# Fused attention, int8 linear and two post-layernorms as one hand-synchronised five-engine pipeline over four batches

A Trainium2 kernel in raw Bass, reviewed for correctness before it was run.

## The reference

~~~python
import numpy as np
import jax
import jax.numpy as jnp
def _softmax(x, axis=-1):
    return jax.nn.softmax(x, axis=axis)
def _gelu(x):
    return jax.nn.gelu(x, approximate=True)
def _silu(x):
    return jax.nn.silu(x)
def _sigmoid(x):
    return jax.nn.sigmoid(x)
def _layernorm(x, axis=-1, eps=1e-05):
    m = jnp.mean(x, axis=axis, keepdims=True)
    v = jnp.var(x, axis=axis, keepdims=True)
    return (x - m) / jnp.sqrt(v + eps)
def _scatter_add(tgt, idx, src, axis=0):
    return tgt.at[idx].add(src)
def _segment_sum(src, seg, n):
    return jax.ops.segment_sum(src, seg, n)
kernel_name = 'mk_seq_postln_d1_jaxref_r8_76947e'
def setup_inputs(seed: int=0):
    np.random.seed(seed)
    _w = jnp.asarray
    def _L0_attn_setup():
        import jax, jax.numpy as jnp
        import numpy as np
        B, T, HID = (2, 256, 256)
        H, HKV = (16, 4)
        D = HID // H
        G = H // HKV
        ROPE_BASE = 1000000.0
        DTYPE = jnp.bfloat16
        def rotate_half(x):
            half = x.shape[-1] // 2
            return jnp.concatenate([-x[..., half:], x[..., :half]], axis=-1)
        key = jax.random.key(seed)
        ks = jax.random.split(key, 8)
        s = 0.02
        return {'x': jax.random.normal(ks[0], (B, T, HID), dtype=DTYPE), 'Wq': (jax.random.normal(ks[1], (HID, H * D), dtype=jnp.float32) * s).astype(DTYPE), 'bq': jnp.zeros((H * D,), dtype=DTYPE), 'Wk': (jax.random.normal(ks[2], (HID, HKV * D), dtype=jnp.float32) * s).astype(DTYPE), 'bk': jnp.zeros((HKV * D,), dtype=DTYPE), 'Wv': (jax.random.normal(ks[3], (HID, HKV * D), dtype=jnp.float32) * s).astype(DTYPE), 'bv': jnp.zeros((HKV * D,), dtype=DTYPE), 'Wo': (jax.random.normal(ks[4], (H * D, HID), dtype=jnp.float32) * s).astype(DTYPE)}
    _L0_attn_in = _L0_attn_setup()
    def _L0_ffn_setup():
        import jax, jax.numpy as jnp
        import numpy as np
        EPS = 1e-07
        def per_token_quant_int8(x, eps=EPS):
            absmax = jnp.max(jnp.abs(x), axis=-1, keepdims=True)
            scale = jnp.maximum(absmax, eps) / 127.0
            q = jnp.clip(jnp.round(x / scale), -128, 127).astype(jnp.int8)
            return (q, scale)
        key = jax.random.key(seed)
        k1, k2, k3, k4 = jax.random.split(key, 4)
        B, S, IN, OUT = (4, 512, 256, 256)
        x = jax.random.normal(k1, (B, S, IN), dtype=jnp.float32)
        weight = jax.random.randint(k2, (OUT, IN), -127, 128, dtype=jnp.int32).astype(jnp.int8)
        w_scale = jax.random.uniform(k3, (OUT, 1), dtype=jnp.float32) * 0.01 + 0.0001
        bias = jax.random.normal(k4, (OUT,), dtype=jnp.float32)
        return {'x': x, 'weight': weight, 'w_scale': w_scale, 'bias': bias}
    _L0_ffn_in = _L0_ffn_setup()
    _d = {'L0_attn_x': _L0_attn_in['x'], 'L0_attn_Wq': _L0_attn_in['Wq'], 'L0_attn_bq': _L0_attn_in['bq'], 'L0_attn_Wk': _L0_attn_in['Wk'], 'L0_attn_bk': _L0_attn_in['bk'], 'L0_attn_Wv': _L0_attn_in['Wv'], 'L0_attn_bv': _L0_attn_in['bv'], 'L0_attn_Wo': _L0_attn_in['Wo'], 'L0_ffn_weight': _L0_ffn_in['weight'], 'L0_ffn_w_scale': _L0_ffn_in['w_scale'], 'L0_ffn_bias': _L0_ffn_in['bias']}
    _x0 = _d['L0_attn_x']
    _d['L0_attn_x'] = jax.random.normal(jax.random.fold_in(jax.random.key(seed), 1), (4, 512, 256), dtype=_x0.dtype)
    del _x0
    return _d
def reference(L0_attn_x, L0_attn_Wq, L0_attn_bq, L0_attn_Wk, L0_attn_bk, L0_attn_Wv, L0_attn_bv, L0_attn_Wo, L0_ffn_weight, L0_ffn_w_scale, L0_ffn_bias):
    def _L0_attn_ref(x, Wq, bq, Wk, bk, Wv, bv, Wo):
        import jax, jax.numpy as jnp
        import numpy as np
        B, T, HID = (2, 256, 256)
        H, HKV = (16, 4)
        D = HID // H
        G = H // HKV
        ROPE_BASE = 1000000.0
        DTYPE = jnp.bfloat16
        def rotate_half(x):
            half = x.shape[-1] // 2
            return jnp.concatenate([-x[..., half:], x[..., :half]], axis=-1)
        b, t, _ = x.shape
        dt = x.dtype
        half = D // 2
        inv_freq = 1.0 / ROPE_BASE ** (jnp.arange(half, dtype=jnp.float32) / half)
        ang = jnp.outer(jnp.arange(t, dtype=jnp.float32), inv_freq)
        cos = jnp.concatenate([jnp.cos(ang), jnp.cos(ang)], axis=-1).astype(dt)[None, :, None, :]
        sin = jnp.concatenate([jnp.sin(ang), jnp.sin(ang)], axis=-1).astype(dt)[None, :, None, :]
        q = (x @ Wq + bq).reshape(b, t, H, D)
        k = (x @ Wk + bk).reshape(b, t, HKV, D)
        v = (x @ Wv + bv).reshape(b, t, HKV, D)
        q = q * cos + rotate_half(q) * sin
        k = k * cos + rotate_half(k) * sin
        qg = q.reshape(b, t, HKV, G, D)
        scale = D ** (-0.5)
        attn = jnp.einsum('bikgd,bjkd->bkgij', qg, k) * scale
        causal = jnp.tril(jnp.ones((t, t), dtype=bool))
        attn = jnp.where(causal, attn, jnp.finfo(dt).min)
        p = jax.nn.softmax(attn.astype(jnp.float32), axis=-1).astype(dt)
        out = jnp.einsum('bkgij,bjkd->bikgd', p, v).reshape(b, t, H * D)
        return out @ Wo
    def _L0_ffn_ref(x, weight, w_scale, bias):
        import jax, jax.numpy as jnp
        import numpy as np
        EPS = 1e-07
        def per_token_quant_int8(x, eps=EPS):
            absmax = jnp.max(jnp.abs(x), axis=-1, keepdims=True)
            scale = jnp.maximum(absmax, eps) / 127.0
            q = jnp.clip(jnp.round(x / scale), -128, 127).astype(jnp.int8)
            return (q, scale)
        q, in_scale = per_token_quant_int8(x)
        acc = jnp.einsum('bsk,nk->bsn', q, weight, preferred_element_type=jnp.int32)
        out = acc.astype(jnp.float32) * in_scale * w_scale[:, 0] + bias
        return out.astype(jnp.float16)
    x = L0_attn_x
    x = _layernorm(x + _L0_attn_ref(x, L0_attn_Wq, L0_attn_bq, L0_attn_Wk, L0_attn_bk, L0_attn_Wv, L0_attn_bv, L0_attn_Wo), axis=-1)
    x = _layernorm(x + _L0_ffn_ref(x, L0_ffn_weight, L0_ffn_w_scale, L0_ffn_bias), axis=-1)
    return x
_drawn_inputs = setup_inputs
def setup_inputs(seed=0):
    import zlib
    import numpy as np
    out = dict(_drawn_inputs(seed))
    spreads = {'L0_attn_bq': (0.0, 0.8), 'L0_attn_bk': (0.0, 0.8), 'L0_attn_bv': (0.0, 0.1)}
    factors = {'L0_attn_Wq': 8.0, 'L0_attn_Wk': 8.0, 'L0_attn_Wv': 3.987}
    for name, (base, spread) in spreads.items():
        noise = np.random.default_rng([zlib.crc32(name.encode()), seed]).standard_normal(out[name].shape)
        drawn = base * np.exp(spread * noise) if base else spread * noise
        out[name] = jnp.asarray(drawn.astype(out[name].dtype))
    for name, factor in factors.items():
        out[name] = (out[name] * factor).astype(out[name].dtype)
    return out
~~~

## The kernel

A first version; none has passed the check yet.

The kernel runs the whole layer on one core. It does the QKV projection with rotary embedding, causal grouped-query attention, the output projection and layernorm, then the per-token int8 linear and a second layernorm. A front pass finds each query's score maximum and places its negative, split into a high and a low bf16 row, beside the query vectors, so the score matmul yields shifted scores ready for `Exp`. One shared step list drives every engine, so batch n's front work overlaps batch n-1's attention and the dense tail. Semaphore targets are computed from unit, tile and pair numbers.

~~~python
import concourse.bass as bass
from concourse import mybir
from contextlib import ExitStack
BATCH, SEQ, HID = 4, 512, 256
HEADS, GROUPS, DH = 16, 4, 16
GH = HEADS // GROUPS
TOK = 128
TILES = SEQ // TOK
SUB = 32
SUBS = TOK // SUB
QKH = GROUPS * (GH + 1)
QKC = QKH * DH
VC = GROUPS * DH
KC = HID // 128
ROWS = 32
DA = DH + 2
VA = DH + 1
SCALE = DH ** -0.5
NEG = -3.3895313892515355e38
LN_EPS = 1e-5
Q_EPS = 1e-7
ROUND = 12582912.0
PAIRS = TILES // 2
C_IDENT, C_MASK, C_SEL, C_TRI, C_COS, C_SIN = 0, 128, 640, 768, 832, 832 + TILES * DH
C_ALL = C_SIN + TILES * DH
SCORE_RING, FRONT_RING, PROB_RING = 2, 3, 4
PV_LAG = 2
def score_units():
    return [(i, j, g) for i in range(TILES) for j in range(i + 1) for g in range(GROUPS)]
def front_units(i):
    out = []
    for t in range(0, SUBS, 2):
        wide = SUB * (i * SUBS + t + 2)
        if 2 * wide <= 512:
            out += [(t, 2, wide, g) for g in range(GROUPS)]
        else:
            out += [(t + a, 1, wide - SUB + SUB * a, g) for a in range(2) for g in range(GROUPS)]
    return out
UNITS = score_units()
NU = len(UNITS)
FRONTS = [front_units(i) for i in range(TILES)]
NF = sum(len(f) for f in FRONTS)
F_BASE = [sum(len(f) for f in FRONTS[:i]) for i in range(TILES)]
SIDE_FRONT = 3 * TILES
SIDE_PAIR = 4
DENSE = ["unmix", "mix", "norm1", "quant", "spread", "linear", "stats2", "norm2"]
SIDE_STEPS = {"project", "turn", "peak", "unmix", "mix", "spread", "linear"}
def section_steps(front, old_pair, back):
    slots = NU if back else NF
    todo = [[] for _ in range(slots + PV_LAG + 4)]
    if back:
        for i in range(1, TILES):
            todo[3 * i - 2].append(("hand", i))
    if front:
        for i in range(TILES):
            todo[3 * i + 1].append(("project", i))
            todo[3 * i + 2].append(("rotate", i))
            todo[3 * i + 3].append(("turn", i))
        n = 0
        for i in range(TILES):
            for m in range(len(FRONTS[i])):
                at = max(4 + n * (slots - 4) // NF, 3 * i + 4)
                todo[at].append(("max", i, m))
                n += 1
            todo[at + 1].append(("peak", i))
    if old_pair:
        for c, name in enumerate(DENSE):
            todo[2 * c + 1].append((name, PAIRS - 1))
    if back:
        done = max(k for k, u in enumerate(UNITS) if u[0] == 1) + PV_LAG + 1
        for c, name in enumerate(DENSE):
            todo[done + 2 * c].append((name, 0))
    steps = [("hand", 0)] if back else []
    for s, more in enumerate(todo):
        if back and s < NU:
            steps.append(("score", s))
        steps += more
        if back and 0 <= s - PV_LAG < NU:
            steps.append(("weigh", s - PV_LAG))
    return steps
def constants():
    import numpy as np
    table = np.zeros((128, C_ALL), np.float32)
    p = np.arange(128)
    table[:, C_IDENT:C_IDENT + 128] = np.eye(128)
    column = np.arange(512)
    token = column // 128 * SUB + column % SUB
    table[:, C_MASK:C_MASK + 512] = np.where(p[:, None] > token[None, :], NEG, 0.0)
    table[:, C_SEL:C_SEL + 128] = (p[:, None] % SUB == p[None, :] % SUB)
    table[:, C_TRI:C_TRI + SUB] = np.where(np.arange(SUB)[None, :] > p[:, None] % SUB, NEG, 0.0)
    table[:, C_TRI + SUB:C_TRI + 2 * SUB] = NEG
    half = DH // 2
    inv_freq = (np.float32(1.0) / np.float32(1000000.0) ** (np.arange(half, dtype=np.float32) / np.float32(half)))
    angle = np.outer(np.arange(SEQ, dtype=np.float32), inv_freq.astype(np.float32)).astype(np.float32)
    cos = np.concatenate([np.cos(angle), np.cos(angle)], axis=1)
    sin = np.concatenate([-np.sin(angle), np.sin(angle)], axis=1)
    table[:, C_COS:C_COS + TILES * DH] = cos.reshape(TILES, TOK, DH).transpose(1, 0, 2).reshape(TOK, -1)
    table[:, C_SIN:C_SIN + TILES * DH] = sin.reshape(TILES, TOK, DH).transpose(1, 0, 2).reshape(TOK, -1)
    return table
def build(nc, x, xT, Wq, bq, Wk, bk, Wv, bv, Wo, wT, w_scale, bias, table, out):
    fp32, bf16, fp16, int8, int32 = (
        mybir.dt.float32, mybir.dt.bfloat16, mybir.dt.float16, mybir.dt.int8, mybir.dt.int32)
    ALU, ACT, AX = mybir.AluOpType, mybir.ActivationFunctionType, mybir.AxisListType
    ctx = ExitStack()
    with ctx:
        def sb(name, shape, dt):
            return ctx.enter_context(nc.sbuf_tensor(name, shape, dt))
        def pb(name):
            return ctx.enter_context(nc.psum_tensor(name, [128, 512], fp32))
        def sem(name):
            return ctx.enter_context(nc.semaphore(name))
        tab = sb("tab", [128, C_ALL], bf16)
        ident = tab[:, C_IDENT:C_IDENT + 128]
        causal = tab[:, C_MASK:C_MASK + 512]
        sel = tab[:, C_SEL:C_SEL + 128]
        tri = tab[:, C_TRI:C_TRI + 2 * SUB]
        cosr = tab[:, C_COS:C_COS + TILES * DH].rearrange("p (i d) -> p i d", d=DH)
        sinr = tab[:, C_SIN:C_SIN + TILES * DH].rearrange("p (i d) -> p i d", d=DH)
        wqkv = sb("wqkv", [128, KC, QKC + VC], bf16)
        bqkv = sb("bqkv", [1, QKC + VC], bf16)
        ones = sb("ones", [1, 128], bf16)
        wo = sb("wo", [128, KC, HID], bf16)
        w8 = sb("w8", [128, KC, HID // 4], int32)
        wf = sb("wf", [128, KC, HID], bf16)
        wsc = sb("wsc", [128, HID], fp32)
        bfc = sb("bfc", [128, 2, HID], fp32)
        mhalf = sb("mhalf", [128, 2], fp32)
        xt = sb("xt", [128, KC, BATCH * SEQ], bf16)
        xres = sb("xres", [128, BATCH * TILES, HID], bf16)
        qkv = sb("qkv", [128, TILES, QKC + VC], bf16)
        rot1 = sb("rot1", [128, 2, QKC], bf16)
        rot2 = sb("rot2", [128, 2, QKC], bf16)
        roped = sb("roped", [128, 2, GH + 1, GROUPS, ROWS], bf16)
        qA = sb("qA", [128, TILES, 512], bf16)
        kA = sb("kA", [128, SEQ], bf16)
        nmax = sb("nmax", [128, TILES, GROUPS, SUBS], fp32)
        peak = sb("peak", [128, TILES, GROUPS, 2, SUBS], bf16)
        peakT = sb("peakT", [GROUPS * 2 * SUBS, TILES, 128], bf16)
        qB = sb("qB", [128, TILES, 512], bf16)
        kB = sb("kB", [128, SEQ], bf16)
        vB = sb("vB", [128, TILES, GROUPS, VA], bf16)
        prob = sb("prob", [128, PROB_RING, 512], bf16)
        rden = sb("rden", [128, HEADS], fp32)
        att = sb("att", [128, TILES, HID], bf16)
        attT = sb("attT", [128, 4, 128], bf16)
        h1 = sb("h1", [128, 2, HID], fp32)
        stat = sb("stat", [128, 2, 6], fp32)
        mom = sb("mom", [128, 2, 2], fp32)
        vare = sb("vare", [128, 2], fp32)
        rstd = sb("rstd", [128, 2], fp32)
        x1 = sb("x1", [128, 2, HID], bf16)
        amax = sb("amax", [128, 2], fp32)
        qsc = sb("qsc", [128, 2], bf16)
        qscf = sb("qscf", [128, 2], fp32)
        qrec = sb("qrec", [128, 2], fp32)
        ratio = sb("ratio", [128, 2, HID], bf16)
        q8 = sb("q8", [128, 2, HID], bf16)
        q8T = sb("q8T", [128, 4, 128], bf16)
        fo = sb("fo", [128, 2, HID], fp32)
        f16 = sb("f16", [128, 2, HID], fp16)
        h2 = sb("h2", [128, 2, HID], fp32)
        stat2 = sb("stat2", [128, 2, 6], fp32)
        mom2 = sb("mom2", [128, 2, 2], fp32)
        vare2 = sb("vare2", [128, 2], fp32)
        rstd2 = sb("rstd2", [128, 2], fp32)
        y = sb("y", [128, 2, HID], fp32)
        score_ps = [pb(f"score_ps{n}") for n in range(SCORE_RING)]
        front_ps = [pb(f"front_ps{n}") for n in range(FRONT_RING)]
        side_ps = [pb(f"side_ps{n}") for n in range(2)]
        mix_ps = pb("mix_ps")
        mixed = mix_ps[:, 0:HEADS * VA].rearrange("p (h c) -> p h c", c=VA)
        table_in, weights_in, wo_in, dense_in = sem("table_in"), sem("weights_in"), sem("wo_in"), sem("dense_in")
        xt0_in, xt_in, xres_in = sem("xt0_in"), sem("xt_in"), sem("xres_in")
        pool_set, ones_set = sem("pool_set"), sem("ones_set")
        rotated, roped_ok, turned, fronted, max_ok = (
            sem("rotated"), sem("roped_ok"), sem("turned"), sem("fronted"), sem("max_ok"))
        peak_ok, peak_in, handed = sem("peak_ok"), sem("peak_in"), sem("handed")
        scored, probs_ok, weighed, den_ok, att_ok = (
            sem("scored"), sem("probs_ok"), sem("weighed"), sem("den_ok"), sem("att_ok"))
        stat_ok, mom_ok, vare_ok, rstd_ok, x1_ok = (
            sem("stat_ok"), sem("mom_ok"), sem("vare_ok"), sem("rstd_ok"), sem("x1_ok"))
        amax_ok, qsc_ok, ratio_ok, q8_ok = sem("amax_ok"), sem("qsc_ok"), sem("ratio_ok"), sem("q8_ok")
        fo_ok, f16_ok, h2_ok = sem("fo_ok"), sem("f16_ok"), sem("h2_ok")
        stat2_ok, mom2_ok, vare2_ok, rstd2_ok, y_ok, stored = (
            sem("stat2_ok"), sem("mom2_ok"), sem("vare2_ok"), sem("rstd2_ok"), sem("y_ok"), sem("stored"))
        side_full = [sem(f"side_full{n}") for n in range(2)]
        side_free = [sem(f"side_free{n}") for n in range(2)]
        def need(eng, s, v):
            if not isinstance(v, int) or v > 0:
                eng.wait_ge(s, v)
        def settled(eng, s, v):
            eng.wait_ge(s, v)
        class Side:
            def __init__(self, before):
                self.n, self.before, self.used = 0, before, {}
            def take(self, step):
                if step[0] in SIDE_STEPS:
                    self.used[step] = self.n % 2, self.before + self.n // 2
                    self.n += 1
                return self.used.get(step)
            def filled(self, eng, step):
                bank, turn = self.used[step]
                eng.wait_ge(side_full[bank], turn + 1)
            def emptied(self, eng, step):
                bank, turn = self.used[step]
                eng.wait_ge(side_free[bank], turn + 1)
        def sections(eng, run):
            f, p, last = 3 * TILES // 2, 2, BATCH - 1
            run(section_steps(True, False, False), 0, None, Side(0))
            run(section_steps(True, False, True), 1, 0, Side(f))
            for b in range(1, last):
                run(section_steps(True, True, True), b + 1, b, Side((b - 1) * (f + 2 * p) + 2 * f + p))
            run(section_steps(False, True, True), None, last, Side((last - 1) * (f + 2 * p) + 2 * f + p))
            run([(name, PAIRS - 1) for name in DENSE], None, BATCH, Side((last - 1) * (f + 2 * p) + 2 * f + 3 * p))
        def pair_number(b, pair):
            return PAIRS * b + pair if pair < PAIRS - 1 else PAIRS * b - 1
        block = ctx.enter_context(nc.Block())
        @block.sync
        def _(sp):
            xT_v = xT.rearrange("(c p) t -> p c t", p=128)
            out_v = out.rearrange("b (n m p) d -> (b n) p m d", p=128, m=2)
            sp.dma_start(xt[:, :, 0:SEQ], xT_v[:, :, 0:SEQ]).then_inc(xt0_in, 16)
            for c in range(KC):
                dst = wqkv[:, c, 0:QKC].rearrange("p (g d) -> p g d", g=GROUPS)
                rows = slice(c * 128, (c + 1) * 128)
                sp.dma_start(dst[:, :, 0:GH * DH], Wq[rows, :].rearrange("p (g d) -> p g d", g=GROUPS)).then_inc(weights_in, 16)
                sp.dma_start(dst[:, :, GH * DH:], Wk[rows, :].rearrange("p (g d) -> p g d", g=GROUPS)).then_inc(weights_in, 16)
            sp.dma_start(wqkv[:, :, QKC:], Wv.rearrange("(c p) d -> p c d", p=128)).then_inc(weights_in, 16)
            brow = bqkv[:, 0:QKC].rearrange("p (g d) -> p g d", g=GROUPS)
            sp.dma_start(brow[:, :, 0:GH * DH], bq.rearrange("(a g d) -> a g d", a=1, g=GROUPS)).then_inc(weights_in, 16)
            sp.dma_start(brow[:, :, GH * DH:], bk.rearrange("(a g d) -> a g d", a=1, g=GROUPS)).then_inc(weights_in, 16)
            sp.dma_start(bqkv[:, QKC:], bv.rearrange("(a d) -> a d", a=1)).then_inc(weights_in, 16)
            sp.dma_start(xt[:, :, SEQ:], xT_v[:, :, SEQ:]).then_inc(xt_in, 16)
            sp.dma_start(xres[:, :, :], x.rearrange("(s p) d -> p s d", p=128)).then_inc(xres_in, 16)
            def run(steps, n, b, side):
                for step in steps:
                    side.take(step)
                    kind, i = step[0:2]
                    if kind == "peak":
                        side.emptied(sp, step)
                        for g in range(GROUPS):
                            sp.dma_start(qA[ROWS * g + DH:ROWS * g + DA, i, :].rearrange("a (t c) -> a t c", c=128),
                                         peakT[2 * SUBS * g:2 * SUBS * (g + 1), i, :]).then_inc(peak_in, 16)
                    elif kind == "norm2":
                        s = pair_number(b, i)
                        sp.wait_ge(y_ok, 2 * (s + 1))
                        sp.dma_start(out_v[s, :, :, :], y[:, :, :]).then_inc(stored, 16)
            sections(sp, run)
            sp.wait_ge(stored, 16 * BATCH * PAIRS)
        @block.gpsimd
        def _(pool):
            pool.memset(roped[:, :, :, :, :], 0.0).then_inc(pool_set, 1)
            pool.memset(vB[:, :, :, :], 1.0).then_inc(pool_set, 1)
            pool.memset(mhalf[:, :], -0.5).then_inc(pool_set, 1)
            pool.wait_ge(pool_set, 3)
            pool.memset(roped[:, :, GH, :, DH:DA], 1.0).then_inc(pool_set, 1)
            pool.wait_ge(pool_set, 4)
            def run(steps, n, b, side):
                for step in steps:
                    side.take(step)
                    kind, i = step[0:2]
                    if kind == "hand":
                        if i == 0:
                            need(pool, scored, NU * b)
                            need(pool, weighed, NU * b)
                        settled(pool, pool_set, 4)
                        pool.wait_ge(peak_in, (TILES * b + i + 1) * 16 * GROUPS)
                        pool.tensor_copy(kB[:, i * TOK:(i + 1) * TOK], kA[:, i * TOK:(i + 1) * TOK]).then_inc(handed, 1)
                        pool.tensor_copy(qB[:, i, :], qA[:, i, :]).then_inc(handed, 1)
                        pool.tensor_copy(vB[:, i, :, 0:DH],
                                         qkv[:, i, QKC:].rearrange("p (g d) -> p g d", d=DH)).then_inc(handed, 1)
                    elif kind == "rotate":
                        u = TILES * n + i
                        pool.wait_ge(rotated, 3 * (u + 1))
                        need(pool, turned, u - 1)
                        for g in range(GROUPS):
                            sums = pool.tensor_tensor(
                                roped[:, i % 2, :, g, 0:DH],
                                rot1[:, i % 2, :].rearrange("p (g h d) -> p g h d", g=GROUPS, d=DH)[:, g],
                                rot2[:, i % 2, :].rearrange("p (g h d) -> p g h d", g=GROUPS, d=DH)[:, g],
                                ALU.add).then_inc(roped_ok, 1)
                    elif kind == "mix":
                        s = pair_number(b, i)
                        settled(pool, pool_set, 4)
                        pool.wait_ge(mom_ok, 2 * (s + 1))
                        pool.tensor_scalar(vare[:, :], mom[:, :, 1], LN_EPS, None, ALU.add).then_inc(vare_ok, 1)
                        pool.wait_ge(vare_ok, s + 1)
                        pool.tensor_tensor(rstd[:, :], vare[:, :], mhalf[:, :], ALU.pow).then_inc(rstd_ok, 1)
                    elif kind == "spread":
                        if isinstance(b, int) and b == 0:
                            pool.wait_ge(dense_in, 16 * 4)
                            pool.tensor_copy(wf[:, :, :], w8[:, :, :].bitcast(int8)).then_inc(pool_set, 1)
                    elif kind == "linear":
                        s = pair_number(b, i)
                        pool.wait_ge(fo_ok, s + 1)
                        side.emptied(pool, step)
                        pool.tensor_tensor(f16[:, :, :], fo[:, :, :], bfc[:, :, :], ALU.add).then_inc(f16_ok, 1)
                        pool.wait_ge(f16_ok, s + 1)
                        pool.tensor_tensor(h2[:, :, :], f16[:, :, :], x1[:, :, :], ALU.add).then_inc(h2_ok, 1)
                    elif kind == "stats2":
                        s = pair_number(b, i)
                        settled(pool, pool_set, 4)
                        pool.wait_ge(mom2_ok, 2 * (s + 1))
                        pool.tensor_scalar(vare2[:, :], mom2[:, :, 1], LN_EPS, None, ALU.add).then_inc(vare2_ok, 1)
                        pool.wait_ge(vare2_ok, s + 1)
                        pool.tensor_tensor(rstd2[:, :], vare2[:, :], mhalf[:, :], ALU.pow).then_inc(rstd2_ok, 1)
            sections(pool, run)
        @block.scalar
        def _(act):
            act.dma_start(tab[:, :], table).then_inc(table_in, 16)
            act.dma_start(wo[:, :, :], Wo.rearrange("(c p) d -> p c d", p=128)).then_inc(wo_in, 16)
            act.dma_start(w8[:, :, :], wT.rearrange("(c p) d -> p c d", p=128)).then_inc(dense_in, 16)
            act.dma_start(wsc[:, :], w_scale.rearrange("d a -> a d").broadcast_to([128, HID])).then_inc(dense_in, 16)
            for m in range(2):
                act.dma_start(bfc[:, m, :], bias.rearrange("(a d) -> a d", a=1).broadcast_to([128, HID])).then_inc(dense_in, 16)
            def run(steps, n, b, side):
                for step in steps:
                    side.take(step)
                    kind, i = step[0:2]
                    if kind == "score":
                        k = i
                        act.wait_ge(scored, NU * b + k + 1)
                        need(act, weighed, NU * b + k + 1 - PROB_RING)
                        act.activation(prob[:, k % PROB_RING, :].rearrange("p (h t c) -> p t h c", h=GH, c=SUB),
                                       score_ps[k % SCORE_RING][:, :].rearrange("p (t h c) -> p t h c", h=GH, c=SUB),
                                       ACT.Exp, scale=SCALE).then_inc(probs_ok, 1)
                    elif kind == "project":
                        bank, _ = side.used[step]
                        side.filled(act, step)
                        need(act, handed, 3 * (TILES * (n - 1) + i + 1))
                        act.activation(qkv[:, i, :], side_ps[bank][:, 0:QKC + VC], ACT.Copy).then_inc(side_free[bank], 1)
                    elif kind == "turn":
                        bank, _ = side.used[step]
                        side.filled(act, step)
                        src = side_ps[bank][:, 0:(GH + 1) * 64].bitcast(bf16)
                        act.activation(qA[:, i, :].rearrange("p (t h c) -> p h t c", h=GH, c=SUB),
                                       src[:, 0:GH * TOK].rearrange("p (h t c) -> p h t c", h=GH, c=SUB),
                                       ACT.Copy).then_inc(turned, 1)
                        act.activation(kA[:, i * TOK:(i + 1) * TOK], src[:, GH * TOK:], ACT.Copy)\
                           .then_inc(side_free[bank], 1)
                    elif kind == "peak":
                        bank, _ = side.used[step]
                        side.filled(act, step)
                        need(act, peak_in, (TILES * (n - 1) + i + 1) * 16 * GROUPS)
                        act.activation(peakT[:, i, :], side_ps[bank][0:32, 0:64].bitcast(bf16), ACT.Copy)\
                           .then_inc(side_free[bank], 1)
                    elif kind == "unmix":
                        bank, _ = side.used[step]
                        side.filled(act, step)
                        act.activation(attT[:, :, :],
                                       side_ps[bank][:, 0:256].bitcast(bf16).rearrange("p (a c) -> p a c", c=128),
                                       ACT.Copy).then_inc(side_free[bank], 1)
            sections(act, run)
        @block.vector
        def _(dve):
            dve.memset(ones[:, :], 1.0).then_inc(ones_set, 1)
            def run(steps, n, b, side):
                for step in steps:
                    side.take(step)
                    kind, i = step[0:2]
                    if kind == "rotate":
                        u = TILES * n + i
                        if isinstance(n, int) and n == 0 and i == 0:
                            dve.wait_ge(table_in, 16)
                        side.emptied(dve, ("project", i))
                        need(dve, roped_ok, GROUPS * (u - 1))
                        a = qkv[:, i, 0:QKC].rearrange("p (h d) -> p h d", d=DH)
                        r1 = rot1[:, i % 2, :].rearrange("p (h d) -> p h d", d=DH)
                        r2 = rot2[:, i % 2, :].rearrange("p (h d) -> p h d", d=DH)
                        lo, hi = slice(0, DH // 2), slice(DH // 2, DH)
                        dve.tensor_tensor(r2[:, :, lo], a[:, :, hi],
                                          sinr[:, i:i + 1, lo].broadcast_to([128, QKH, DH // 2]), ALU.mult).then_inc(rotated, 1)
                        dve.tensor_tensor(r2[:, :, hi], a[:, :, lo],
                                          sinr[:, i:i + 1, hi].broadcast_to([128, QKH, DH // 2]), ALU.mult).then_inc(rotated, 1)
                        dve.tensor_tensor(r1, a, cosr[:, i:i + 1, :].broadcast_to([128, QKH, DH]), ALU.mult).then_inc(rotated, 1)
                    elif kind == "max":
                        m = step[2]
                        t, nb, wide, g = FRONTS[i][m]
                        f = F_BASE[i] + m
                        dve.wait_ge(fronted, NF * n + f + 1)
                        src = front_ps[f % FRONT_RING][:, 0:nb * wide].rearrange("p (a w) -> p a w", w=wide)
                        dve.tensor_reduce(nmax[:, i, g, t:t + nb], src, AX.X, ALU.max, negate=True).then_inc(max_ok, 1)
                    elif kind == "peak":
                        u = TILES * n + i
                        dve.wait_ge(max_ok, NF * n + F_BASE[i] + len(FRONTS[i]))
                        dve.tensor_copy(peak[:, i, :, 0, :], nmax[:, i, :, :]).then_inc(peak_ok, 1)
                        dve.wait_ge(peak_ok, 2 * u + 1)
                        dve.tensor_tensor(peak[:, i, :, 1, :], nmax[:, i, :, :], peak[:, i, :, 0, :],
                                          ALU.subtract).then_inc(peak_ok, 1)
                    elif kind == "weigh":
                        k = i
                        tile, j, g = UNITS[k]
                        if j == tile and g == GROUPS - 1:
                            s = TILES * b + tile
                            dve.wait_ge(weighed, NU * b + k + 1)
                            dve.reciprocal(rden[:, :], mixed[:, :, DH]).then_inc(den_ok, 1)
                            dve.wait_ge(den_ok, s + 1)
                            dve.tensor_tensor(att[:, tile, :].rearrange("p (h d) -> p h d", d=DH), mixed[:, :, 0:DH],
                                              rden[:, :].unsqueeze(2).broadcast_to([128, HEADS, DH]), ALU.mult)\
                               .then_inc(att_ok, 1)
                    elif kind == "mix":
                        s = pair_number(b, i)
                        bank, _ = side.used[step]
                        side.filled(dve, step)
                        if isinstance(b, int) and b == 0:
                            dve.wait_ge(xres_in, 16)
                        dve.tensor_tensor(h1[:, :, :], side_ps[bank][:, :].rearrange("p (m d) -> p m d", m=2),
                                          xres[:, bass.ds(2 * s, 2), :], ALU.add).then_inc(side_free[bank], 1)
                        side.emptied(dve, step)
                        for m in range(2):
                            dve.bn_stats(stat[:, m, :], h1[:, m, :]).then_inc(stat_ok, 1)
                        settled(dve, ones_set, 1)
                        dve.wait_ge(stat_ok, 2 * (s + 1))
                        for m in range(2):
                            dve.bn_aggr(mom[:, m, :], stat[:, m, :]).then_inc(mom_ok, 1)
                    elif kind == "norm1":
                        s = pair_number(b, i)
                        dve.wait_ge(rstd_ok, s + 1)
                        need(dve, h2_ok, s)
                        for m in range(2):
                            dve.tensor_scalar(x1[:, m, :], h1[:, m, :], mom[:, m, 0:1], rstd[:, m:m + 1],
                                              ALU.subtract, ALU.mult).then_inc(x1_ok, 1)
                        dve.wait_ge(x1_ok, 2 * (s + 1))
                        dve.tensor_reduce(amax[:, :], x1[:, :, :], AX.X, ALU.max, apply_absolute_value=True).then_inc(amax_ok, 1)
                    elif kind == "quant":
                        s = pair_number(b, i)
                        dve.wait_ge(amax_ok, s + 1)
                        dve.tensor_scalar(qsc[:, :], amax[:, :], Q_EPS, 1.0 / 127.0, ALU.max, ALU.mult).then_inc(qsc_ok, 1)
                        dve.wait_ge(qsc_ok, 3 * s + 1)
                        dve.reciprocal(qrec[:, :], qsc[:, :]).then_inc(qsc_ok, 1)
                        dve.tensor_copy(qscf[:, :], qsc[:, :]).then_inc(qsc_ok, 1)
                        dve.wait_ge(qsc_ok, 3 * s + 3)
                        for m in range(2):
                            dve.tensor_scalar(ratio[:, m, :], x1[:, m, :], qrec[:, m:m + 1], None, ALU.mult).then_inc(ratio_ok, 1)
                        dve.wait_ge(ratio_ok, 2 * (s + 1))
                        dve.tensor_scalar(q8[:, :, :], ratio[:, :, :], ROUND, ROUND, ALU.add, ALU.subtract).then_inc(q8_ok, 1)
                    elif kind == "spread":
                        bank, _ = side.used[step]
                        side.filled(dve, step)
                        dve.tensor_scalar(q8T[:, :, :],
                                          side_ps[bank][:, 0:256].bitcast(bf16).rearrange("p (a c) -> p a c", c=128),
                                          -128.0, 127.0, ALU.max, ALU.min).then_inc(side_free[bank], 1)
                    elif kind == "linear":
                        s = pair_number(b, i)
                        bank, _ = side.used[step]
                        side.filled(dve, step)
                        if isinstance(b, int) and b == 0:
                            dve.wait_ge(dense_in, 16 * 4)
                        need(dve, f16_ok, s)
                        for m in range(2):
                            dve.scalar_tensor_tensor(out=fo[:, m, :], in0=side_ps[bank][:, m * HID:(m + 1) * HID],
                                                     scalar=qscf[:, m:m + 1], in1=wsc[:, :], op0=ALU.mult, op1=ALU.mult)\
                               .then_inc(side_free[bank] if m else fo_ok, 1)
                    elif kind == "stats2":
                        s = pair_number(b, i)
                        dve.wait_ge(h2_ok, s + 1)
                        for m in range(2):
                            dve.bn_stats(stat2[:, m, :], h2[:, m, :]).then_inc(stat2_ok, 1)
                        settled(dve, ones_set, 1)
                        dve.wait_ge(stat2_ok, 2 * (s + 1))
                        for m in range(2):
                            dve.bn_aggr(mom2[:, m, :], stat2[:, m, :]).then_inc(mom2_ok, 1)
                    elif kind == "norm2":
                        s = pair_number(b, i)
                        dve.wait_ge(rstd2_ok, s + 1)
                        need(dve, stored, 16 * s)
                        for m in range(2):
                            dve.tensor_scalar(y[:, m, :], h2[:, m, :], mom2[:, m, 0:1], rstd2[:, m:m + 1],
                                              ALU.subtract, ALU.mult).then_inc(y_ok, 1)
            sections(dve, run)
        @block.tensor
        def _(pe):
            pe.wait_ge(ones_set, 1)
            pe.wait_ge(xt0_in, 16)
            pe.wait_ge(weights_in, 16 * 8)
            def run(steps, n, b, side):
                for step in steps:
                    used = side.take(step)
                    kind, i = step[0:2]
                    if kind in SIDE_STEPS:
                        bank, turn = used
                        need(pe, side_free[bank], turn)
                        flat, half = side_ps[bank][:, :], side_ps[bank][:, :].bitcast(bf16)
                    if kind == "score":
                        k = i
                        tile, j, g = UNITS[k]
                        need(pe, probs_ok, NU * b + k + 1 - SCORE_RING)
                        if j == 0 and g == 0:
                            pe.wait_ge(handed, 3 * (TILES * b + tile) + 2)
                        rows = slice(ROWS * g, ROWS * g + DA)
                        mm = pe.matmul(score_ps[k % SCORE_RING][:, :], kB[rows, j * TOK:(j + 1) * TOK], qB[rows, tile, :],
                                       start=True, stop=j < tile)
                        if j == tile:
                            mm = pe.matmul(score_ps[k % SCORE_RING][:, :], ident, causal, start=False, stop=True)
                        mm.then_inc(scored, 1)
                    elif kind == "weigh":
                        k = i
                        tile, j, g = UNITS[k]
                        pe.wait_ge(probs_ok, NU * b + k + 1)
                        if j == 0 and g == 0:
                            need(pe, att_ok, TILES * b + tile)
                            pe.wait_ge(handed, 3 * (TILES * b + tile) + 3)
                        pr = prob[:, k % PROB_RING, :].rearrange("p (h c) -> p h c", h=GH)
                        for h in range(GH):
                            mm = pe.matmul(mixed[:, GH * g + h, :], pr[:, h, :], vB[:, j, g, :],
                                           start=(j == 0 and g == 0 and h == 0), stop=(j == tile), skip_group_check=True)
                        mm.then_inc(weighed, 1)
                    elif kind == "project":
                        if i == 0 and isinstance(n, int) and n == 1:
                            pe.wait_ge(xt_in, 16)
                        pe.matmul(flat[:, 0:QKC + VC], ones[:, :], bqkv[:, :], start=True, stop=False)
                        for c in range(KC):
                            mm = pe.matmul(flat[:, 0:QKC + VC], xt[:, c, bass.ds(SEQ * n + TOK * i, TOK)], wqkv[:, c, :],
                                           start=False, stop=c == KC - 1)
                        mm.then_inc(side_full[bank], 1)
                    elif kind == "turn":
                        if isinstance(n, int) and n == 0 and i == 0:
                            pe.wait_ge(table_in, 16)
                            pe.wait_ge(pool_set, 4)
                        pe.wait_ge(roped_ok, GROUPS * (TILES * n + i + 1))
                        for h in range(GH + 1):
                            mm = pe.transpose(half[:, h * TOK:(h + 1) * TOK],
                                              roped[:, i % 2, h, :, :].rearrange("p g r -> p (g r)"), ident)
                        mm.then_inc(side_full[bank], 1)
                    elif kind == "max":
                        m = step[2]
                        t, nb, wide, g = FRONTS[i][m]
                        f = F_BASE[i] + m
                        if m == 0:
                            pe.wait_ge(turned, TILES * n + i + 1)
                            side.emptied(pe, ("turn", i))
                        need(pe, max_ok, NF * n + f + 1 - FRONT_RING)
                        rows, low = slice(ROWS * g, ROWS * g + DH), slice(ROWS * g, ROWS * (g + 1))
                        bankf = front_ps[f % FRONT_RING]
                        for a in range(nb):
                            at = a * wide
                            pe.matmul(bankf[:, at:at + wide], qA[rows, i, (t + a) * 128:(t + a + 1) * 128], kA[rows, 0:wide],
                                      start=True, stop=False)
                            own = SUB * (i * SUBS + t + a)
                            mm = pe.matmul(bankf[:, at + own:at + wide], sel[low, :], tri[low, 0:wide - own],
                                           start=False, stop=True)
                        mm.then_inc(fronted, 1)
                    elif kind == "peak":
                        u = TILES * n + i
                        pe.wait_ge(peak_ok, 2 * (u + 1))
                        pe.transpose(half[0:32, 0:128], peak[:, i, :, :, :].rearrange("p g a t -> p (g a t)"), ident)\
                          .then_inc(side_full[bank], 1)
                    elif kind == "unmix":
                        s = pair_number(b, i)
                        pe.wait_ge(att_ok, 2 * (s + 1))
                        for a in range(4):
                            mm = pe.transpose(half[:, a * 128:(a + 1) * 128],
                                              att[:, 2 * i + a // 2, a % 2 * 128:(a % 2 + 1) * 128], ident)
                        mm.then_inc(side_full[bank], 1)
                    elif kind == "mix":
                        side.emptied(pe, ("unmix", i))
                        if isinstance(b, int) and b == 0:
                            pe.wait_ge(wo_in, 16)
                        for a in range(4):
                            mm = pe.matmul(flat[:, a // 2 * HID:(a // 2 + 1) * HID], attT[:, a, :], wo[:, a % 2, :],
                                           start=a % 2 == 0, stop=a % 2 == 1)
                        mm.then_inc(side_full[bank], 1)
                    elif kind == "spread":
                        s = pair_number(b, i)
                        pe.wait_ge(q8_ok, s + 1)
                        for a in range(4):
                            mm = pe.transpose(half[:, a * 128:(a + 1) * 128],
                                              q8[:, a // 2, a % 2 * 128:(a % 2 + 1) * 128], ident)
                        mm.then_inc(side_full[bank], 1)
                    elif kind == "linear":
                        side.emptied(pe, ("spread", i))
                        if isinstance(b, int) and b == 0:
                            pe.wait_ge(pool_set, 5)
                        for a in range(4):
                            mm = pe.matmul(flat[:, a // 2 * HID:(a // 2 + 1) * HID], q8T[:, a, :], wf[:, a % 2, :],
                                           start=a % 2 == 0, stop=a % 2 == 1)
                        mm.then_inc(side_full[bank], 1)
            sections(pe, run)
INPUTS = {
    "x": "L0_attn_x", "Wq": "L0_attn_Wq", "bq": "L0_attn_bq", "Wk": "L0_attn_Wk", "bk": "L0_attn_bk",
    "Wv": "L0_attn_Wv", "bv": "L0_attn_bv", "Wo": "L0_attn_Wo",
    "w_scale": "L0_ffn_w_scale", "bias": "L0_ffn_bias",
}
def kernel(**inputs):
    import numpy as np
    import concourse.bacc as bacc
    from concourse.bass_utils import run_bass_kernel_spmd
    given = {name: np.ascontiguousarray(inputs[source]) for name, source in INPUTS.items()}
    given["x"] = given["x"].reshape(BATCH * SEQ, HID)
    arrays = dict(given)
    arrays["xT"] = np.ascontiguousarray(given["x"].T)
    arrays["wT"] = np.ascontiguousarray(np.asarray(inputs["L0_ffn_weight"]).T).view(np.int32)
    arrays["table"] = constants().astype(given["x"].dtype)
    nc = bacc.Bacc("TRN2", target_bir_lowering=False, num_devices=1)
    aps = {name: nc.dram_tensor(f"in_{name}", a.shape, mybir.dt.from_np(a.dtype), kind="ExternalInput").ap()
           for name, a in arrays.items()}
    out = nc.dram_tensor("out", (BATCH, SEQ, HID), mybir.dt.float32, kind="ExternalOutput").ap()
    build(nc, out=out, **aps)
    result = run_bass_kernel_spmd(nc, [{f"in_{name}": a for name, a in arrays.items()}], core_ids=[0])
    return result.results[0]["out"]
~~~

## The check

The check is the build for the chip, then a run in the instruction-level simulator with its race detector on. The run must end, and the outputs must be finite and agree with the reference within bounds. The ways it can end:

A. it passes
B. a data race: two accesses to the same memory (SBUF, PSUM or DRAM) that nothing orders, a PSUM bank conflict among them
C. a semaphore race: a wait that different increments can meet, or an increment or clear that is not ordered with a wait and can change what the wait sees
D. deadlock or hang: instructions wait on each other for ever, whether the build finds the cycle, the simulator stops, or the run times out
E. NaN or inf turns up in an output or on the way
F. wrong values: finite, but they differ from the reference by more than the check allows
G. a read of memory that was never written or still holds another tile's data, or an access out of bounds
H. the build refuses the kernel: no space, an operand or instruction that the hardware rules do not allow, or a check of the builder such as low-precision accumulation
I. the chip stops the program with an error

## The review, before the run

**Counts.** `NU` is 40, and `NF` is 8+8+16+16 = 48. The sections hold 12, 16, 20, 20, 8 and 4 side steps. All are even, and halved they give the `Side` bases 0, 6, 14, 24, 34 and 38, which match the code. The eight PSUM tensors (2+3+2+1) fill the eight banks exactly.

**Deadlock.** All engines walk the same step order, and each wait names an earlier step or an earlier stage of the same step. `hand i` sits at slot 3i-2, before `project i` at 3i+1. Pair 0's `unmix` is at slot 14, after unit 11 is weighed at slot 13. No cycle was found.

**PSUM.**
- Score banks wait on `probs_ok` at `k+1-SCORE_RING`, and front banks on `max_ok` at `f+1-FRONT_RING`. Side banks wait on `side_free`.
- `mixed` is restarted only after `att_ok`. Its single `start` clears the bank, so other heads overwrite on first write and then add.
- A front matmul opens `at:at+wide`, but its `stop` covers only `at+own:at+wide`. The written-bits are right; a strict group check is a small risk.

**SBUF reuse.**
- `prob`: `weighed` at `k+1-4`, safe.
- `rot1`/`rot2`: `roped_ok` at 4(u-1), safe. `roped`: `turned` at u-1, safe.
- `qkv`, `qA`, `kA`: `project` waits on `handed`, and `turn` follows it on the same engine behind `side.filled`, which also covers PE's earlier `max` reads of `kA`, safe.
- `kB`, `qB`, `vB`: `scored` and `weighed` at `NU*b`, safe.
- `x1`, `fo` and `y`: `h2_ok`, `f16_ok` and `stored`, safe. Only one store is ever in flight.
- Same-engine read-after-write on `h1`, `stat`, `x1`, `qsc`, `ratio`, `vare` and `f16` is waited on each time.

**Layout and numerics.**
- The (t h c) query columns agree with `causal`, `sel` and `tri`. `own` and `wide` give 64 or 32 masked columns.
- `NEG` plus a score stays finite in fp32. `vB`'s ones column gives the denominator, and no unwritten bytes are read.
- bf16 scale, magic-number rounding, the fp16 linear output and the fp32 result follow the reference. Layernorm is more exact than the bf16 reference, so a few int8 values may move by one.

**Builder.** The peak copy writes a `[2, 4, 128]` destination from an `[8, 128]` source. Element order agrees, but a shape-equality check would refuse it. Matmul operands start at partitions 0, 32, 64 and 96, which is legal.

**Least trusted: `peak_in`.** For each tile, SP waits only for `side.emptied(sp, step)`. It then issues four DMAs, each with `.then_inc(peak_in, 16)`. Nothing makes tile i+1's DMAs wait for tile i's.

In the first section all four tiles can be issued back to back. The guard in ACT's `peak` step is `need(act, peak_in, (TILES * (n - 1) + i + 1) * 16 * GROUPS)`, which is skipped at n=0. In later batches it covers only the previous batch. So up to 16 DMAs, 256 increments in all, may be outstanding on this one semaphore.

GpSimd consumes intermediate totals: `pool.wait_ge(peak_in, (TILES * b + i + 1) * 16 * GROUPS)`. `hand 0` asks for 64 and `hand 1` for 128. Three DMAs of tile 0 plus one of tile 1 also make 64. `qB` could then be copied with one group's peak rows still zero from the `turn` copy.

The Trainium skill's "DMA: Bandwidth & Descriptors" page says completion is not FIFO per issuing engine and asks for one semaphore per in-flight slot. By its rule these copies use k=2 engines. The sequencer then posts 14 of each 16 increments at once, so the total of 64 proves even less.

The other load semaphores are safe: `weights_in` (8×16) and `dense_in` (4×16) are waited on only at their full totals, and `xt0_in` is separate from `xt_in`. `peak_in` alone mixes overlapping DMAs with partial waits. It escapes only if the checker treats one queue's DMAs as finishing in order. In simulated time the tiles are probably far enough apart that the values come out right, so a semaphore finding is likelier than wrong numbers.

A 0.29, B 0.07, C 0.41, D 0.02, E 0.01, F 0.06, G 0.01, H 0.11, I 0.02

Forecast: C

## The result

The version failed with a semaphore race.

~~~text
SemaphoreRace: SP (I-69) increments semaphore 115:peak_in from 64 to 80 and is not ordered after Pool (I-192)'s wait for it >= 64, which can be met by SP (I-64) (incremented it to 16), SP (I-65) (incremented it to 32), SP (I-66) (incremented it to 48), SP (I-67) (incremented it to 64) and also by SP (I-65) (incremented it to 32), SP (I-66) (incremented it to 48), SP (I-67) (incremented it to 64) and this update: on hardware the wait may pass after either.
~~~

## The repair

A later version passed the same check. Against the failing version:

~~~diff
--- before.py
+++ after.py
@@ -174,7 +174,8 @@
         pool_set, ones_set = sem("pool_set"), sem("ones_set")
         rotated, roped_ok, turned, fronted, max_ok = (
             sem("rotated"), sem("roped_ok"), sem("turned"), sem("fronted"), sem("max_ok"))
-        peak_ok, peak_in, handed = sem("peak_ok"), sem("peak_in"), sem("handed")
+        peak_ok, handed = sem("peak_ok"), sem("handed")
+        peak_in = [sem(f"peak_in{i}") for i in range(TILES)]
         scored, probs_ok, weighed, den_ok, att_ok = (
             sem("scored"), sem("probs_ok"), sem("weighed"), sem("den_ok"), sem("att_ok"))
         stat_ok, mom_ok, vare_ok, rstd_ok, x1_ok = (
@@ -240,7 +241,7 @@
                         side.emptied(sp, step)
                         for g in range(GROUPS):
                             sp.dma_start(qA[ROWS * g + DH:ROWS * g + DA, i, :].rearrange("a (t c) -> a t c", c=128),
-                                         peakT[2 * SUBS * g:2 * SUBS * (g + 1), i, :]).then_inc(peak_in, 16)
+                                         peakT[2 * SUBS * g:2 * SUBS * (g + 1), i, :]).then_inc(peak_in[i], 16)
                     elif kind == "norm2":
                         s = pair_number(b, i)
                         sp.wait_ge(y_ok, 2 * (s + 1))
@@ -264,7 +265,7 @@
                             need(pool, scored, NU * b)
                             need(pool, weighed, NU * b)
                         settled(pool, pool_set, 4)
-                        pool.wait_ge(peak_in, (TILES * b + i + 1) * 16 * GROUPS)
+                        pool.wait_ge(peak_in[i], (b + 1) * 16 * GROUPS)
                         pool.tensor_copy(kB[:, i * TOK:(i + 1) * TOK], kA[:, i * TOK:(i + 1) * TOK]).then_inc(handed, 1)
                         pool.tensor_copy(qB[:, i, :], qA[:, i, :]).then_inc(handed, 1)
                         pool.tensor_copy(vB[:, i, :, 0:DH],
@@ -341,7 +342,7 @@
                     elif kind == "peak":
                         bank, _ = side.used[step]
                         side.filled(act, step)
-                        need(act, peak_in, (TILES * (n - 1) + i + 1) * 16 * GROUPS)
+                        need(act, peak_in[i], n * 16 * GROUPS)
                         act.activation(peakT[:, i, :], side_ps[bank][0:32, 0:64].bitcast(bf16), ACT.Copy)\
                            .then_inc(side_free[bank], 1)
                     elif kind == "unmix":
~~~

## Why

**The lines.** Every `peak` step on SP waits only for its side bank, `side.emptied(sp, step)`. It then issues four DMAs into `qA`, each ending `.then_inc(peak_in, 16)`. One semaphore serves all four tiles of all batches. Pool waits on running totals of it: `pool.wait_ge(peak_in, (TILES * b + i + 1) * 16 * GROUPS)`.

**Placing the message.** `peak_in` starts at zero, is never cleared, and rises 64 per `peak` step.
- I-64 to I-67 take it from 0 to 64. They are the four group copies of tile 0 in the first section.
- I-69 takes it from 64 to 80. It is the fifth increment, so it is group 0 of tile 1 in the same section.
- Pool's target is 64 only for `b` = 0, `i` = 0, which is `hand 0` of the second section.

**Why the wait is ambiguous.** Pool means 64 to say that tile 0's four copies have landed. SP does not wait for those copies before it issues tile 1's, and no wait on SP's path to I-69 comes after Pool's `hand 0`. All five DMAs can therefore be in flight when Pool waits. Then 4 × 16 is reached by I-64 to I-67, or by I-65, I-66, I-67 and I-69. In the second case group 0's peak rows have not landed and Pool copies `qA` into `qB` too early. This is the pair of sets the tool prints.

The same pattern holds for `hand 1` and `hand 2` in the first batch, at 128 and 192, and for `hand 0` to `hand 2` of every later batch. The message names one wait, so those cases are read from the code.

ACT's `need(act, peak_in, (TILES * (n - 1) + i + 1) * 16 * GROUPS)` has partial targets too, such as 64 at `n` = 1, `i` = 0, but it is not ambiguous. In those sections `project` for tile 3 stands before `peak` for tile 0 (both in slot 10). At `n` = 1 that `project` waits for `handed` to reach 12, which comes after Pool's `hand 3` has waited for 256. The next batch's peak DMAs cannot yet be issued, so 256 takes all sixteen DMAs of the first section. Later batches follow the same order.

**The repair.** `peak_in = [sem(f"peak_in{i}") for i in range(TILES)]` gives each tile its own count, and SP adds to `peak_in[i]`. A later tile's DMA can no longer stand in for an earlier one's.

Pool now waits for `(b + 1) * 16 * GROUPS`, which is exactly the four copies of that tile for every batch so far. The four still share a semaphore, but only their full sum is waited on.

The next batch cannot supply counts early either, by this chain:
- Pool waits on `peak_in[i]`, then its copies raise `handed`.
- ACT's `project` for tile `i` of the next batch waits for those three `handed` increments.
- `rotate`, `turn`, `max` and `peak` follow, and SP's next DMAs for that tile wait on the side bank that ACT's `peak` copy frees.

ACT's wait becomes `need(act, peak_in[i], n * 16 * GROUPS)`. It is still skipped at `n` = 0, where `peakT` has no earlier reader. It comes before ACT's `peakT` write, which frees the bank SP waits on, so it too has one set of increments.

This cures the fault rather than silencing the check: each wait now implies that its own bytes have landed. All lines of the diff belong to the cure. Splitting the declaration of `peak_ok, handed` is bookkeeping for it. Since nothing else changed and the later version passed, the other parts of the kernel met this check as they stood.

**Not settled.** Whether any bytes were stale in the failing run is not shown. Making SP wait for each tile's total before the next tile's DMAs might also have served (not run), at the cost of serialising them.

## On a chip

Harm is possible: the Trainium skill's "DMA: Bandwidth & Descriptors" page says DMA completion is not FIFO per issuing engine and reports stale reads on trn2 when DMAs in flight shared a semaphore. If its rule gives these copies two engines, 14 of 16 increments are posted at issue, so five issued DMAs already give 70 and satisfy a wait for 64. By the code the late rows are a per-query shift of the scores, and `turn` leaves zeros there, so softmax divides the error out unless `Exp` overflows or underflows; wrong outputs may therefore be rare, and none was shown (not run).

## The review in hindsight

The review was right, and its example matches the tool's message: "Three DMAs of tile 0 plus one of tile 1 also make 64." What decided it was asking of each DMA semaphore whether any wait uses less than the total that may be outstanding. `weights_in` and `dense_in` passed that test because they are waited on only at full totals, and `peak_in` failed it.

The review treated ACT's `need(act, peak_in, ...)` only as a guard that is skipped at n=0 and covers the previous batch. That was right: by the time ACT reaches it, its `project` for tile 3 has waited for Pool's `hand 3`, so the previous batch's copies have all landed. The repair changed that line because `peak_in` became a list.

The 0.29 left for a pass rested on the checker perhaps treating one queue's DMAs as finishing in order. The message shows that it does not. The doubts about the `[2, 4, 128]` copy shape and the group check did not come true in this check, as the later version passed with that copy's operands and the matmul flags unchanged.

## What to carry to other kernels

For each semaphore that DMAs raise, list every DMA that can be in flight on it at once, add their sum to the count that earlier waits prove has landed, and compare that total with every wait value. If a wait asks for more than the proven count but less than that total, another subset may meet it, and issuing the DMAs from one queue does not order their completion. Give each slot or tile its own semaphore and wait only for the full total of that slot. Then check that a chain of waits keeps the slot's next use behind every wait on the current one.
